# A change to a kernel

A Trainium2 kernel in raw Bass for eight cores. Each change is traced through the code before it is run; then its result is given, and at the end why.

## The inputs

From the reference program:

~~~python
kernel_name = 'mk_seq_preln_d1_jaxref_2048_6dfbfe'
def setup_inputs(seed: int = 0):
    np.random.seed(seed)
    _w = jnp.asarray
    def _L0_attn_setup():
        import jax, jax.numpy as jnp
        import numpy as np
        IN_FEATURES = 2048
        HEAD_NUM = 64
        D = IN_FEATURES // HEAD_NUM
        SCALE = float(np.sqrt(D))
        key = jax.random.key(seed)
        ks = jax.random.split(key, 9)
        F = IN_FEATURES
        x = jax.random.normal(ks[0], (4, 1024, F), dtype=jnp.float32)
        w = lambda k: jax.random.normal(k, (F, F), dtype=jnp.float32) * 0.02
        b = lambda k: jax.random.normal(k, (F,), dtype=jnp.float32) * 0.01
        return {'x': x, 'Wq': w(ks[1]), 'bq': b(ks[2]), 'Wk': w(ks[3]), 'bk': b(ks[4]), 'Wv': w(ks[5]), 'bv': b(ks[6]), 'Wo': w(ks[7]), 'bo': b(ks[8])}
    _L0_attn_in = _L0_attn_setup()
    def _L0_ffn_setup():
        import jax, jax.numpy as jnp
        import numpy as np
        DIM = 2048
        HID = 5632
        ZERO_POINT = 128.0
        def _qlinear(x, wq, scale):
            W = (wq.astype(jnp.float32) - ZERO_POINT) * scale[:, None]
            return jnp.einsum('bsd,hd->bsh', x, W)
        key = jax.random.key(seed)
        ks = jax.random.split(key, 7)
        B, S = (4, 2048)
        sg = jax.random.uniform(ks[1], (HID,)) * (0.02 / np.sqrt(DIM)) + 0.0001
        su = jax.random.uniform(ks[3], (HID,)) * (0.02 / np.sqrt(DIM)) + 0.0001
        sd = jax.random.uniform(ks[5], (DIM,)) * (0.02 / np.sqrt(HID)) + 0.0001
        return {'x': jax.random.normal(ks[0], (B, S, DIM), dtype=jnp.float32), 'wq_gate': jax.random.randint(ks[2], (HID, DIM), 0, 256, dtype=jnp.int32), 's_gate': sg, 'wq_up': jax.random.randint(ks[4], (HID, DIM), 0, 256, dtype=jnp.int32), 's_up': su, 'wq_down': jax.random.randint(ks[6], (DIM, HID), 0, 256, dtype=jnp.int32), 's_down': sd}
    _L0_ffn_in = _L0_ffn_setup()
    _d = {
        "L0_attn_x": _L0_attn_in["x"],
        "L0_attn_Wq": _L0_attn_in["Wq"],
        "L0_attn_bq": _L0_attn_in["bq"],
        "L0_attn_Wk": _L0_attn_in["Wk"],
        "L0_attn_bk": _L0_attn_in["bk"],
        "L0_attn_Wv": _L0_attn_in["Wv"],
        "L0_attn_bv": _L0_attn_in["bv"],
        "L0_attn_Wo": _L0_attn_in["Wo"],
        "L0_attn_bo": _L0_attn_in["bo"],
        "L0_ffn_wq_gate": _L0_ffn_in["wq_gate"],
        "L0_ffn_s_gate": _L0_ffn_in["s_gate"],
        "L0_ffn_wq_up": _L0_ffn_in["wq_up"],
        "L0_ffn_s_up": _L0_ffn_in["s_up"],
        "L0_ffn_wq_down": _L0_ffn_in["wq_down"],
        "L0_ffn_s_down": _L0_ffn_in["s_down"],
    }
    _x0 = _d["L0_attn_x"]
    _d["L0_attn_x"] = jax.random.normal(jax.random.fold_in(jax.random.key(seed), 1), (2, 4096, 2048), dtype=_x0.dtype)
    del _x0
    return _d
~~~

## The kernel

This version passes the check below. Parts that the changes do not touch are left out, as marked.

~~~python
import math
import numpy as np
import concourse.bass as bass
import concourse.mybir as mybir
from concourse.bass_utils import run_bass_kernel_spmd
F32 = mybir.dt.float32
BF16 = mybir.dt.bfloat16
I32 = mybir.dt.int32
AF = mybir.ActivationFunctionType
ALU = mybir.AluOpType
AX = mybir.AxisListType
D = 2048
HID = 5632
NH = 32
NP = 16
TB = 4096
TO = 1024
INVS = 1.0 / math.sqrt(32.0)
EPS = 1e-5
NHC = 44
GRP = 8
NB = 32 * NP
VISIT = (0, 3, 6, 9, 12)
GAPS = [x for x in range(32) if x % 16 not in VISIT]
LATE = 64
def later(p):
    return [(p, "q", 0, ()), (p, "q", 1, ())] + [(p, "k", i, ()) for i in range(8)] + \
           [(p, "v", i, ()) for i in (0, 4, 1, 5, 2, 6, 3, 7)]
PARTS = [
# ... lines 30 to 38 left out
STREAM = [(1, "k", 7, ()), (1, "q", 0, ()), (1, "q", 1, ())]
STREAM += [(1, "v", i, ()) for i in (0, 4, 1, 5, 2, 6, 3, 7)]
STREAM += [g for p in range(2, NP) for g in later(p)]
MAIN = [g for part in PARTS for g in part] + STREAM
VORD = [[i for (p, w, i, _) in MAIN if (p, w) == (x, "v")] for x in range(NP)]
RND = ["QAB", "ABQ"] + ["QAB"] * (NP - 2)
ROUND_AT = {6: (1, "A"), 12: (1, "B"), 19: (1, "Q")}
T_AT = {21: 1}
for _p in range(2, NP):
    ROUND_AT.update({32 * (_p - 1) + _x: (_p, _r) for _x, _r in ((16, "Q"), (25, "A"), (28, "B"))})
    T_AT[32 * (_p - 1) + 30] = _p
SQUARES = {13: (0, (0, 2)), 14: (0, (1, 3)), 24: (1, (0, 2)), 28: (1, (1, 3))}
EVAC = {"q": 4, "k": 2, "v": 1, "n": 1, "t": 1}
HEADN = sum(len(part) for part in PARTS)
FIRST, PER = 16 * 11 - LATE, 16 * 18
def target(b):
    w, k = b // 32, len([x for x in GAPS if x <= b % 32])
    if w == 0:
        return (FIRST * k + 21) // 22
    if w == NP - 1:
        return FIRST + (w - 1) * PER + min(LATE, 8 * k)
    return FIRST + (w - 1) * PER + (PER * k + 21) // 22
def rounds(order):
    return sum(len(sides) for (_, _, _, sides) in order)
def quota(tt):
    if tt < 4:
        return 0
    g = tt // 4 - 1
    count = [16 * len(o) + rounds(o) for o in PARTS]
    return sum(count[:g]) + (count[g] * (tt % 4 + 1) + 3) // 4
GR, BANK, PREV, last = [], [], [], {4: None, 5: None, 6: None, 7: None}
ENDS0, ENDS = [[] for _ in range(33)], [[] for _ in range(NB)]
def ended(group, bank, slot):
    PREV.append(last[bank])
    last[bank] = len(GR)
    GR.append(group)
    BANK.append(bank)
    slot.append(group)
_done = _tt = 0
for _m, (_p, _w, _i, _sides) in enumerate([g for o in PARTS for g in o]):
    for _step in range(16):
        for _r in [_r for (_s, _r) in _sides if _s == _step] + [None]:
            _done += 1
            while _tt < 32 and quota(_tt) < _done:
                _tt += 1
            if _r is not None:
                ended((_p, "t", 0) if _r == "t" else (_p, "n", _r), 4 + (_m + 2) % 4, ENDS0[_tt])
    ended((_p, _w, _i), 4 + _m % 4, ENDS0[_tt])
HEADG = len(GR)
_done = 0
for _b in range(NB):
# ... lines 90 to 92 left out
    if _b in T_AT:
        ended((T_AT[_b], "t", 0), _other, ENDS[_b])
    while _done < target(_b):
        _done += 1
        if _done % 16 == 0:
            _n = _done // 16 - 1
            ended(STREAM[_n][:3], 6 + (HEADN + _n) % 2, ENDS[_b])
GIX = {g: n for n, g in enumerate(GR)}
NG = len(GR)
ON_ACT = [n < HEADG and (p, w) in ((0, "k"), (0, "v"), (1, "k")) for n, (p, w, _) in enumerate(GR)]
EV0, EA0 = [0], [0]
for (_, _w, _), _a in zip(GR, ON_ACT):
    EV0.append(EV0[-1] + (0 if _a else EVAC[_w]))
    EA0.append(EA0[-1] + (EVAC[_w] if _a else 0))
LASTG = [GIX[(p, w, i)] for p in range(NP) for (w, i) in (("q", 1), ("k", 7), ("v", 7))]
FN = list(range(NH - 1)) + [NH + 2, NH + 6]
AHEAD = ((1, 0), (1, 1), (0, 0), (0, 1))
OBANK = [(6, 7, 2, 3), (4, 5, 0, 1), (6, 7, 2, 3), (0, 1, 6, 7), (2, 3, 0, 1), (6, 7, 2, 3), (0, 1, 6, 7),
         (2, 3, 0, 1)]
def aside(b):
    return (60 * len([x for x in GAPS if 17 <= x <= b - 32 * (NP - 1)]) + 10) // 11
XBUF = [g % 6 for g in range(24)] + [0, 1, 3, 4] + [0, 5, 1, 0]
XPREV = [max([h for h in range(g) if XBUF[h] == XBUF[g]], default=None) for g in range(32)]
XTURN = [XBUF[:g + 1].count(XBUF[g]) for g in range(32)]
GROUPS = [list(range(g0, min(g0 + GRP, NHC))) for g0 in range(0, NHC, GRP)]
def build():
    nc = bass.Bass("TRN2", target_bir_lowering=False)
    xb = nc.dram_tensor("xb", [TB, D], F32, kind="ExternalInput")
    wq = nc.dram_tensor("wq", [16, 128, D], F32, kind="ExternalInput")
    wk = nc.dram_tensor("wk", [16, 128, D], F32, kind="ExternalInput")
    wv = nc.dram_tensor("wv", [16, 128, D], F32, kind="ExternalInput")
    wo = nc.dram_tensor("wo", [4, 128, 16 * 512], F32, kind="ExternalInput")
    bq = nc.dram_tensor("bq", [D], F32, kind="ExternalInput")
    bk = nc.dram_tensor("bk", [D], F32, kind="ExternalInput")
    bv = nc.dram_tensor("bv", [D], F32, kind="ExternalInput")
    bo = nc.dram_tensor("bo", [D], F32, kind="ExternalInput")
    wg = nc.dram_tensor("wg", [NHC, D, 128], I32, kind="ExternalInput")
    wu = nc.dram_tensor("wu", [NHC, D, 128], I32, kind="ExternalInput")
    wd = nc.dram_tensor("wd", [NHC, 128, D], I32, kind="ExternalInput")
    sg = nc.dram_tensor("sg", [HID], F32, kind="ExternalInput")
    su = nc.dram_tensor("su", [HID], F32, kind="ExternalInput")
    sd = nc.dram_tensor("sd", [D], F32, kind="ExternalInput")
    out = nc.dram_tensor("out", [TO, D], F32, kind="ExternalOutput")
    WT = {"q": wq, "k": wk, "v": wv}
    featd = nc.dram_tensor("featd", [2, 2, NP, 64, 512], BF16)
    wob = nc.dram_tensor("wob", [4, 128, 16 * 512], BF16)
    PB = 16512
    off = [PB]
    def alloc(name, shape, dtype, at=None):
        a = off[0] if at is None else at
        t = nc.alloc_sbuf_tensor_at(name, shape, dtype, offset=a)
        if at is None:
            per = mybir.dt.size(dtype)
            for s in shape[1:]:
                per *= s
            off[0] = a + ((per + 31) // 32) * 32
        return t
    identb = alloc("identb", [128, 128], BF16)
    identf = alloc("identf", [128, 128], F32)
    onesf = alloc("onesf", [128, 128], F32)
# ... lines 153 to 179 left out
    P_END = off[0]
# ... lines 181 to 183 left out
    FL = R3 + 65536
# ... lines 185 to 192 left out
    sq = [alloc("sq0", [128, 512], BF16), alloc("sq1", [128, 512], BF16)]
    qq[0] = [alloc("qq00", [128, TO], BF16), alloc("qq01", [128, TO], BF16)]
    LA = off[0]
    kk[1] = alloc("kk1", [128, TB], BF16)
    pt = [alloc("pt%d" % i, [128, 2 * TO], BF16) for i in range(4)]
    vv[1] = alloc("vv1", [128, TB], BF16)
    qq[1] = [alloc("qq10", [128, TO], BF16), alloc("qq11", [128, TO], BF16)]
    LB = off[0]
    avs = alloc("avs", [128, 512], F32)
    rcp = alloc("rcp", [128, 512], F32)
    fst = [alloc("fst0", [128, 512], BF16), alloc("fst1", [128, 512], BF16)]
    sq += [alloc("sq2", [128, 512], BF16), alloc("sq3", [128, 512], BF16)]
    assert off[0] <= 229344, off[0]
    XAT = [LA + 8192, LA + 16384, R1 + 98304, R1 + 106496, R1 + 114688, R1 + 122880]
    xst = [alloc("xst%d" % i, [128, D], F32, at=a) for i, a in enumerate(XAT)]
# ... lines 208 to 212 left out
    G1 = FL
    featsT = alloc("featsT", [128, 16 * TO], BF16, at=R2)
    res = alloc("res", [128, 8 * D], F32, at=R3)
    owbf = [alloc("owbf0", [128, 16 * 512], BF16, at=R1),
            alloc("owbf1", [128, 16 * 512], BF16, at=R1 + 16384),
            alloc("owbf2", [128, 16 * 512], BF16, at=G1),
            alloc("owbf3", [128, 16 * 512], BF16, at=G1 + 16384)]
    ln2xT = alloc("ln2xT", [128, 16 * TO], BF16, at=R2)
    ln2st = [alloc("ln2st0", [128, D], BF16, at=LA + 24576),
             alloc("ln2st1", [128, D], BF16, at=LA + 28672)]
    bob = alloc("bob", [128, D], F32, at=R3 + 7 * 8192)
    xlast = alloc("xlast", [128, D], F32, at=LB)
    gub = alloc("gub", [128, GRP * TO], BF16, at=R1)
    wdbA = alloc("wdbA", [128, 4 * D], BF16, at=R1 + 16384)
    wdbB = alloc("wdbB", [128, 4 * D], BF16, at=G1)
    sdb = alloc("sdb", [128, D], F32, at=G1 + 16384)
    wdi = alloc("wdi", [128, D], I32, at=G1 + 24576)
    gsil = alloc("gsil", [128, TO], BF16, at=LA + 32768)
    wgi = [alloc("wgi0", [128, D], I32, at=LA),
           alloc("wgi1", [128, D], I32, at=LA + 24576)]
# ... lines 233 to 235 left out
    wub = alloc("wub", [128, D], BF16, at=LA + 20480)
    assert G1 + 32768 <= LA and LA + 34816 <= LB and LB + 8192 <= 229344
    PSA = nc.alloc_psum_tensor("PSA", [128, 4096], F32)
    def bkf(b, n=1):
        return PSA[:, b * 512:(b + n) * 512]
    def bkb(b, n=1):
        return PSA[:, b * 512:(b + n) * 512].bitcast(BF16)
    ln2x3 = ln2xT.ap().rearrange("p (c t) -> p c t", t=TO)
    fts3 = featsT.ap().rearrange("p (a t) -> p a t", t=TO)
    lnx4 = lnxT.ap().rearrange("p (g i c t) -> p g i c t", g=8, i=4, t=128)
    vch = [t.ap().rearrange("p (c x) -> p c x", x=128) for t in vv]
    spr = spread.ap().rearrange("p (h i s) -> p h i s", h=2, i=3)
    mask2 = mask.ap().rearrange("p (h s) -> p h s", h=2)
    WBUF = {0: wb[0], 1: wb[1], 2: wv0, 3: wb[0], 4: wk1}
    def weight(p, w):
        n = 3 * p + "qkv".index(w)
        return WBUF[n] if n in WBUF else wb[n % 2]
    def wload(p, w):
        n = 3 * p + "qkv".index(w)
        return d_w[n % 5], 16 * (n // 5 + 1)
    def emptied(e, n):
        if ON_ACT[n]:
            e.wait_ge(a_ev, EA0[n + 1])
        else:
            e.wait_ge(v_ev, EV0[n + 1])
    from contextlib import ExitStack
    ctx = ExitStack()
    def sem(name):
        return ctx.enter_context(nc.semaphore(name))
    g_set, g_ident, d_rows, p_rows, a_cols = (sem(n) for n in ("g_set", "g_ident", "d_rows", "p_rows", "a_cols"))
    d_x = [sem("d_x%d" % i) for i in range(6)]
    v_st, v_ag, g_ve, g_rs, g_nm, a_ln = (sem(n) for n in ("v_st", "v_ag", "g_ve", "g_rs", "g_nm", "a_ln"))
    p_lt, v_lt, a_lt = sem("p_lt"), sem("v_lt"), sem("a_lt")
    d_w = [sem("d_w%d" % i) for i in range(5)]
    p_mm, v_ev, a_ev, g_sq = sem("p_mm"), sem("v_ev"), sem("a_ev"), sem("g_sq")
    d_v = [sem("d_v0"), sem("d_v1")]
    v_sp, v_mx, a_nl, a_nr, a_bb = (sem(n) for n in ("v_sp", "v_mx", "a_nl", "a_nr", "a_bb"))
    p_qk, a_ex, p_av, v_av, v_sm, v_rc, v_fn, d_ft = (
        sem(n) for n in ("p_qk", "a_ex", "p_av", "v_av", "v_sm", "v_rc", "v_fn", "d_ft"))
    d_f = [sem("d_f0"), sem("d_f1")]
    d_wc, d_bo, v_bo, p_o, v_o = (sem(n) for n in ("d_wc", "d_bo", "v_bo", "p_o", "v_o"))
    p_pre, v_pre = sem("p_pre"), sem("v_pre")
    d_res = [sem("d_res%d" % i) for i in range(8)]
    d_wo = [sem("d_wo%d" % i) for i in range(4)]
    w_st, w_ag, w_nm, b_lnv, b_rs, b_sh, b_ln, p_l2, v_l2, b_l2 = (
        sem(n) for n in ("w_st", "w_ag", "w_nm", "b_lnv", "b_rs", "b_sh", "b_ln", "p_l2", "v_l2", "b_l2"))
    d_sd, d_dn = sem("d_sd"), sem("d_dn")
    d_g = [sem("d_g0"), sem("d_g1")]
    d_u = [sem("d_u0"), sem("d_u1")]
    a_gw, a_uw, v_dw, p_g, p_u, a_si, v_gu, p_d, v_d, d_out = (
        sem(n) for n in ("a_gw", "a_uw", "v_dw", "p_g", "p_u", "a_si", "v_gu", "p_d", "v_d", "d_out"))
    def sync(e):
        def turn_values(p, g):
            n, s = GIX[(p, "v", g)], VORD[p].index(g) % 2
            emptied(e, n)
            e.dma_start_transpose(out=vch[p % 2][:, 4 * g:4 * g + 4, :],
                                  in_=vts[s][:, :]).then_inc(d_v[s], 16)
        turned = 0
        for g in range(32):
            while turned < 8 and XPREV[g] is not None and 4 * turned + 9 <= XPREV[g]:
                turn_values(0, turned)
                turned += 1
            if XPREV[g] is not None:
                e.wait_ge(a_ln, XPREV[g] + 1)
            e.dma_start(out=xst[XBUF[g]][:, :],
                        in_=xb[g * 128:(g + 1) * 128, :]).then_inc(d_x[XBUF[g]], 16)
        for g in range(turned, 8):
            turn_values(0, g)
        def spill(p, h):
            e.wait_ge(v_fn, FN[2 * p + h + 1])
            e.dma_start(out=featd[h, :, p], in_=fst[h][:, :]).then_inc(d_f[h], 16)
        def load_wo(f):
            e.dma_start(out=owbf[f][:, :], in_=wob[f]).then_inc(d_wo[f], 16)
        for w in range(NP - 1):
            if w >= 1:
                for g in VORD[w][4:]:
                    turn_values(w, g)
                spill(w - 1, 1)
            spill(w, 0)
            for g in VORD[w + 1][:4]:
                turn_values(w + 1, g)
        def load_res(i):
            e.dma_start(out=res[:, i * D:(i + 1) * D] if i < 7 else xlast[:, :],
                        in_=xb[i * 128:(i + 1) * 128, :]).then_inc(d_res[i], 16)
        def load_features(a0, a1):
            for h in range(2):
                for f in range(2):
                    r = 64 * h + 32 * f
                    e.dma_start(out=fts3[r:r + 32, a0:a1, :].rearrange("r a (q t) -> r a q t", q=2),
                                in_=featd[h, f, a0:a1].rearrange(
                                    "a (q r) t -> r a q t", q=2)).then_inc(d_ft, 16)
        w = NP - 1
        late = VORD[w][4:]
        e.wait_ge(d_wc, 256)
        e.wait_ge(p_mm, GIX[(w, "v", 5)] + 1)
        load_wo(0)
        turn_values(w, late[0])
        turn_values(w, late[1])
        spill(w - 1, 1)
        turn_values(w, late[2])
        e.wait_ge(p_mm, GIX[(w, "v", 3)] + 1)
        for h in range(2):
            e.wait_ge(d_f[h], 16 * w)
        load_features(0, 8)
        turn_values(w, late[3])
        load_features(8, w)
        load_wo(1)
        load_res(1)
        load_res(0)
        e.wait_ge(v_ev, EV0[NG])
        e.wait_ge(p_av, 32 * w)
        load_wo(2)
        for s in range(2):
            e.wait_ge(d_v[s], 16 * 4 * NP)
        load_wo(3)
        e.wait_ge(p_mm, NG)
        for i in range(2, 7):
            load_res(i)
        e.wait_ge(v_fn, FN[NH])
        load_res(7)
        e.wait_ge(p_av, NB)
        e.wait_ge(a_ex, 2 * NB)
        for hc in range(NHC):
            if hc == 1:
                e.wait_ge(p_l2, 16)
                e.wait_ge(v_bo, 8)
            if hc >= 2:
                e.wait_ge(a_gw, hc - 1)
            e.dma_start(out=wgi[hc % 2].ap().rearrange("p (c x) -> p c x", x=128),
                        in_=wg[hc].rearrange("(c p) x -> p c x", p=128)).then_inc(d_g[hc % 2], 16)
            if hc >= 2:
                e.wait_ge(a_uw, hc - 1)
            e.dma_start(out=wui[hc % 2].ap().rearrange("p (c x) -> p c x", x=128),
                        in_=wu[hc].rearrange("(c p) x -> p c x", p=128)).then_inc(d_u[hc % 2], 16)
            if hc == 0:
# ... lines 371 to 374 left out
        for i in range(8):
            e.wait_ge(v_d, 16 * (len(GROUPS) - 1) + 2 * i + 2)
            e.dma_start(out=out[i * 128:(i + 1) * 128, :],
                        in_=res[:, i * D:(i + 1) * D]).then_inc(d_out, 16)
        e.wait_ge(d_out, 128)
    def gpsimd(e):
        def load_weight(p, w):
            n = 3 * p + "qkv".index(w)
            if n == 3:
                e.wait_ge(p_mm, LASTG[0] + 1)
            elif n == 5:
                e.wait_ge(p_mm, LASTG[1] + 1)
            elif n == 6:
                e.wait_ge(p_mm, LASTG[3] + 1)
            elif n >= 7:
                e.wait_ge(p_mm, LASTG[n - 2] + 1)
            e.dma_start(out=weight(p, w)[:, :], in_=WT[w][p]).then_inc(wload(p, w)[0], 16)
        def square(p, n, c):
            kind, h = RND[p][n], c // 2
            if kind == "Q":
                emptied(e, GIX[(p, "q", c % 2)])
                src_ = qq[p % 2][h][:, (c % 2) * 512:(c % 2 + 1) * 512]
            else:
                g = c % 2 + 2 * (kind == "B")
                emptied(e, GIX[(p, "k", g)])
# ... lines 400 to 411 left out
        for dst, src in ((ldst[0:16, 0:128], bq), (ldst[32:48, 0:128], bk), (ldst[64:80, 0:128], bv),
                         (lds2[0:44, 0:128], sg), (lds2[64:108, 0:128], su)):
            e.dma_start(out=dst, in_=src.ap().rearrange("(a c) -> a c", c=128)).then_inc(d_rows, 16)
        e.affine_select(out=identb[:, :], in_=identb[:, :], compare_op=ALU.not_equal, fill=1.0,
                        base=0, pattern=[[-1, 128]], channel_multiplier=1).then_inc(g_ident, 1)
# ... lines 417 to 429 left out
        def scale_shift(s):
            k = s % 2
            e.wait_ge(v_ag, s + 1)
            if s >= 2:
                e.wait_ge(g_rs, s - 1)
            e.tensor_scalar(out=vpe[k][:, :], in0=mv[k][:, 1:2], scalar1=EPS, scalar2=None,
                            op0=ALU.add).then_inc(g_ve, 1)
            e.wait_ge(g_ve, s + 1)
            if s >= 2:
                e.wait_ge(a_ln, s - 1)
            e.tensor_tensor(out=rstd[k][:, :], in0=vpe[k][:, :], in1=nhalf[:, :],
                            op=ALU.pow).then_inc(g_rs, 1)
            e.wait_ge(g_rs, s + 1)
            e.tensor_scalar(out=negmr[k][:, :], in0=mv[k][:, 0:1], scalar1=-1.0, scalar2=rstd[k][:, :],
                            op0=ALU.mult, op1=ALU.mult).then_inc(g_nm, 1)
        for s in range(32):
            scale_shift(s)
            if s < 3:
                load_weight(0, "qkv"[s])
            if s == 5:
                load_weight(1, "k")
            if s == 12:
                load_weight(1, "q")
            if s in SQUARES:
                for c in SQUARES[s][1]:
                    square(0, SQUARES[s][0], c)
        for c in (0, 2, 1, 3):
            square(0, 2, c)
        load_weight(1, "v")
        for n in range(3):
            for c in (0, 2, 1, 3):
                square(1, n, c)
        for w in "qk":
            load_weight(2, w)
        for p in range(2, NP):
            load_weight(p, "v")
            for n in range(3):
                for c in (0, 2, 1, 3):
                    square(p, n, c)
                if n < 2 and p < 10:
                    f, a = (p - 2) // 2, 2 * ((p - 2) % 2) + n
                    e.dma_start(out=wob[f][:, a * D:(a + 1) * D],
                                in_=wo[f][:, a * D:(a + 1) * D]).then_inc(d_wc, 16)
            if p + 1 < NP:
                for w in "qk":
                    load_weight(p + 1, w)
        e.wait_ge(p_mm, NG)
        e.dma_start(out=bob[:, :],
                    in_=bo.ap().unsqueeze(0).partition_broadcast(128)).then_inc(d_bo, 16)
        e.wait_ge(p_o, 32)
        e.dma_start(out=sdb[:, :],
                    in_=sd.ap().unsqueeze(0).partition_broadcast(128)).then_inc(d_sd, 16)
    def vector(e):
        def half(p, h, g):
            r, c = (g // 4) * 64, h * 2048 + (g % 4) * 512
            return kk[p % 2][r:r + 64, c:c + 512]
        def empty(p, w, i):
            n = GIX[(p, w, i)]
            ps = bkf(BANK[n])
            e.wait_ge(p_mm, n + 1)
            if w == "q":
                for h in range(2):
                    for r in (0, 64):
                        e.tensor_scalar(out=qq[p % 2][h][r:r + 64, i * 512:(i + 1) * 512],
                                        in0=ps[h * 64:(h + 1) * 64, :],
                                        scalar1=bqs[h * 64:(h + 1) * 64, p:p + 1], scalar2=INVS,
                                        op0=ALU.add, op1=ALU.mult).then_inc(v_ev, 1)
            elif w == "k":
                for h in range(2):
                    e.tensor_scalar(out=half(p, h, i), in0=ps[h * 64:(h + 1) * 64, :],
                                    scalar1=bks[h * 64:(h + 1) * 64, p:p + 1], scalar2=None,
                                    op0=ALU.add).then_inc(v_ev, 1)
            elif w == "v":
                s, k = VORD[p].index(i) % 2, 4 * p + VORD[p].index(i) // 2
                if k >= 1:
                    e.wait_ge(d_v[s], 16 * k)
                e.tensor_scalar(out=vts[s][:, :], in0=ps, scalar1=bvs[:, p:p + 1], scalar2=None,
                                op0=ALU.add).then_inc(v_ev, 1)
            elif w == "n":
                c = "ABQ".index(i)
                if p == 0:
                    e.wait_ge(g_ident, 3)
                elif i == RND[p][0]:
                    e.wait_ge(v_sp, 3 * p)
                    e.wait_ge(p_mm, GIX[(p - 1, "t", 0)] + 1)
                e.reduce_max(out=kqm[:, c:c + 1], in_=ps, axis=AX.X).then_inc(v_ev, 1)
                e.wait_ge(v_ev, EV0[n + 1])
                e.tensor_scalar(out=spr[:, :, c, :], in0=mask2, scalar1=kqm[:, c:c + 1], scalar2=None,
                                op0=ALU.mult).then_inc(v_sp, 1)
            else:
                if p >= 1:
                    e.wait_ge(v_ev, EV0[GIX[(p - 1, "t", 0)] + 1])
                both = ps[:, 0:24].rearrange("p (h x) -> p h x", h=2)
                e.reduce_max(out=kmx[:, :], in_=both[:, :, 0:8], axis=AX.X).then_inc(v_mx, 1)
                e.reduce_max(out=qmx[:, :], in_=both[:, :, 8:12], axis=AX.X).then_inc(v_mx, 1)
                e.wait_ge(v_mx, 2 * p + 2)
                if p >= 1:
                    e.wait_ge(a_nl, p)
                e.tensor_tensor(out=nprod[:, :], in0=kmx[:, :], in1=qmx[:, :],
                                op=ALU.mult).then_inc(v_ev, 1)
        def stats(s):
            e.wait_ge(d_x[XBUF[s]], 16 * XTURN[s])
            if s >= 2:
                e.wait_ge(v_ag, s - 1)
            for i in range(4):
                e.bn_stats(out=stat[s % 2][:, 6 * i:6 * i + 6],
                           in_=xst[XBUF[s]][:, 512 * i:512 * (i + 1)]).then_inc(v_st, 1)
        def mean_variance(s):
            k = s % 2
            e.wait_ge(v_st, 4 * (s + 1))
            if s >= 2:
                e.wait_ge(g_nm, s - 1)
            e.bn_aggr(out=mv[k][:, :], in_=stat[k][:, :]).then_inc(v_ag, 1)
# ... lines 543 to 561 left out
        def copy_out(d):
            e.wait_ge(p_av, 16 * (d + 1))
            if d >= 1:
                e.wait_ge(v_fn, FN[d])
            e.tensor_copy(out=rcp[:, :], in_=bkf(5)).then_inc(v_av, 1)
            e.tensor_copy(out=avs[:, :], in_=bkf(4)).then_inc(v_av, 1)
            e.wait_ge(v_av, 2 * d + 1)
            for r in (0, 64):
                e.tensor_tensor(out=rcp[r:r + 64, :], in0=bkf(5)[64 - r:128 - r, :], in1=rcp[r:r + 64, :],
                                op=ALU.add).then_inc(v_sm, 1)
        def divide(d, k):
            p, h = d // 2, d % 2
            if k < 2:
                r = rcp[:, k * 256:(k + 1) * 256]
                e.wait_ge(v_sm, 2 * (d + 1))
                e.reciprocal(out=r, in_=r).then_inc(v_rc, 1)
                return
            e.wait_ge(v_rc, 2 * (d + 1))
            e.wait_ge(v_av, 2 * (d + 1))
            if p < NP - 1:
                if p >= 1:
                    e.wait_ge(d_f[h], 16 * p)
                e.tensor_tensor(out=fst[h][:, :], in0=avs[:, :], in1=rcp[:, :],
                                op=ALU.mult).then_inc(v_fn, 1)
                return
            for qh in range(2):
                for f in range(2):
                    r, o = 64 * f + 32 * qh, 64 * h + 32 * f
                    e.tensor_tensor(out=featsT[o:o + 32, p * TO + qh * 512:p * TO + (qh + 1) * 512],
                                    in0=avs[r:r + 32, :], in1=rcp[r:r + 32, :],
                                    op=ALU.mult).then_inc(v_fn, 1)
        def add_ahead(n):
            qt, fob = AHEAD[n]
            r = res[:, qt * D + fob * 512:qt * D + (fob + 1) * 512]
            e.wait_ge(d_res[qt], 16)
            e.wait_ge(p_pre, n + 1)
            e.scalar_tensor_tensor(out=r, in0=bkf(6 + n), scalar=0.0, in1=r, op0=ALU.add,
                                   op1=ALU.add).then_inc(v_pre, 1)
        def add_bias(qt):
            r = res[:, qt * D:(qt + 1) * D]
            if qt == 0:
                e.wait_ge(d_bo, 16)
            if qt == 1:
                e.wait_ge(v_pre, 2)
            if qt == 7:
                e.wait_ge(v_bo, 7)
            e.wait_ge(d_res[qt], 16)
            e.tensor_add(r, bob[:, :], xlast[:, :] if qt == 7 else r).then_inc(v_bo, 1)
        for b in range(NB):
            w, x = b // 32, b % 32
            if b >= 16 and b % 16 == 0:
                copy_out(b // 16 - 1)
            for (p, kind, i) in ENDS[b]:
                empty(p, kind, i)
            if b >= 16 and 1 <= b % 16 <= 3:
                divide(b // 16 - 1, b % 16 - 1)
            if w == NP - 1 and x in (21, 26):
                add_ahead((x - 21) // 5)
            if w == NP - 1 and x in (28, 30):
                add_bias((x - 28) // 2)
        copy_out(NH - 1)
        for k in range(3):
            divide(NH - 1, k)
        def keep2(qt):
            e.wait_ge(p_l2, 2 * qt + 1)
            e.tensor_copy(out=ln2x3[:, 0:8, qt * 128:(qt + 1) * 128],
                          in_=bkb(4).rearrange("p (c t) -> p c t", t=128)).then_inc(v_l2, 1)
        def add_projection(qt, fob):
            r = res[:, qt * D + fob * 512:qt * D + (fob + 1) * 512]
            e.wait_ge(p_o, 4 * qt + fob + 1)
            e.scalar_tensor_tensor(out=r, in0=bkf(OBANK[qt][fob]), scalar=0.0, in1=r, op0=ALU.add,
                                   op1=ALU.add).then_inc(v_o, 1)
        for qt in range(2):
# ... lines 635 to 664 left out
        for gi, grp in enumerate(GROUPS):
            for jj, hc in enumerate(grp):
                wslot = (jj % 4) * D
                e.wait_ge(d_dn, 16 * (hc + 1))
                if gi >= 1:
                    e.wait_ge(p_d, 16 * gi)
                else:
                    e.wait_ge(p_o, 32)
                e.scalar_tensor_tensor(out=(wdbA if jj < 4 else wdbB)[:, wslot:wslot + D],
                                       in0=wdi[:, :], scalar=-128.0, in1=sdb[:, :], op0=ALU.add,
                                       op1=ALU.mult).then_inc(v_dw, 1)
# ... lines 676 to 680 left out
            for it in range(16):
# ... lines 682 to 684 left out
                if gi >= 1:
                    e.wait_ge(v_d, (gi - 1) * 16 + it + 1)
                e.scalar_tensor_tensor(out=r, in0=bkf(4 if it % 2 == 0 else 6, 2), scalar=0.0,
                                       in1=r, op0=ALU.add, op1=ALU.add).then_inc(v_d, 1)
    def scalar(e):
        def bias(p):
# ... lines 691 to 700 left out
            if p >= 2:
                e.wait_ge(a_ex, 64 * (p - 1))
            e.activation(out=biasB[p % 2][:, :], in_=nroot[:, :], func=AF.Identity, bias=neg1[:, :],
                         scale=-1.0).then_inc(a_bb, 1)
        def columns():
            e.wait_ge(p_rows, 2)
            e.activation(out=bqs[:, :], in_=bkf(6)[:, 0:16], func=AF.Copy, bias=0.0,
                         scale=INVS).then_inc(a_cols, 1)
            for dst, src in ((bks, bkf(6)[:, 32:48]), (bvs, bkf(6)[:, 64:80]),
                             (sgc, bkf(7)[:, 0:NHC]), (suc, bkf(7)[:, 64:64 + NHC])):
                e.copy(out=dst[:, :], in_=src).then_inc(a_cols, 1)
# ... lines 712 to 714 left out
        def empty(p, w, i):
            n = GIX[(p, w, i)]
            ps = bkf(BANK[n])
            e.wait_ge(p_mm, n + 1)
            if w == "v":
                s, k = VORD[p].index(i) % 2, 4 * p + VORD[p].index(i) // 2
                if k >= 1:
                    e.wait_ge(d_v[s], 16 * k)
                e.activation(out=vts[s][:, :], in_=ps, func=AF.Identity, bias=bvs[:, p:p + 1],
                             scale=1.0).then_inc(a_ev, 1)
            else:
                for h in range(2):
                    r, c = (i // 4) * 64, h * 2048 + (i % 4) * 512
                    e.activation(out=kk[p % 2][r:r + 64, c:c + 512], in_=ps[h * 64:(h + 1) * 64, :],
                                 func=AF.Identity, bias=bks[h * 64:(h + 1) * 64, p:p + 1],
                                 scale=1.0).then_inc(a_ev, 1)
# ... lines 731 to 753 left out
        for b in range(NB):
# ... lines 755 to 757 left out
            for qh in range(2):
                i = 2 * b + qh
                e.wait_ge(p_qk, i + 1)
                if b >= 4:
                    e.wait_ge(p_av, b - 3)
                e.activation(out=pt[b % 4][:, qh * TO:(qh + 1) * TO], in_=bkf(2 * qh, 2), func=AF.Exp,
                             bias=biasB[w % 2][:, x // 16:x // 16 + 1], scale=1.0).then_inc(a_ex, 1)
            if x == 31 and w + 1 < NP:
                bias(w + 1)
        def gate_weight(hc):
            e.wait_ge(d_g[hc % 2], 16 * (hc // 2 + 1))
            if hc >= 1:
                e.wait_ge(p_g, hc)
            e.activation(out=wgb[:, :], in_=wgi[hc % 2][:, :], func=AF.Identity, bias=n128[:, :],
                         scale=1.0).then_inc(a_gw, 1)
        def up_weight(hc):
            e.wait_ge(d_u[hc % 2], 16 * (hc // 2 + 1))
            if hc >= 1:
                e.wait_ge(p_u, hc)
            e.activation(out=wub[:, :], in_=wui[hc % 2][:, :], func=AF.Identity, bias=n128[:, :],
                         scale=1.0).then_inc(a_uw, 1)
        def keep2(qt):
            e.wait_ge(p_l2, 2 * qt + 2)
            e.copy(out=ln2x3[:, 8:16, qt * 128:(qt + 1) * 128],
                   in_=bkb(5).rearrange("p (c t) -> p c t", t=128)).then_inc(b_l2, 1)
# ... lines 783 to 818 left out
    def tensor(e):
        e.wait_ge(g_ident, 2)
        def group(p, w, i):
            n = GIX[(p, w, i)]
            if PREV[n] is not None:
                emptied(e, PREV[n])
            return bkf(BANK[n])
        def norm(p, kind):
            n = RND[p].index(kind)
            ps = group(p, "n", kind)
            e.wait_ge(g_sq, 4 * (3 * p + n + 1))
            if p == 0 and n == 0:
                e.wait_ge(g_set, 14)
            for c in range(4):
                t = e.matmul(ps[32 * c:32 * c + 32, :], halves[:, :], sq[c][:, :], start=True, stop=True)
            t.then_inc(p_mm, 1)
        def spread_maxima(p):
            ps = group(p, "t", 0)
            e.wait_ge(v_sp, 3 * (p + 1))
            e.matmul(ps[:, 0:24], onesf[:, :], spread[:, :], start=True, stop=True).then_inc(p_mm, 1)
        def produce(order, part):
            for (p, w, i, sides) in order:
                ps = group(p, w, i)
                if i == 0:
                    e.wait_ge(*wload(p, w))
                if part is not None:
                    e.wait_ge(v_lt, 4 * (part + 1))
                    e.wait_ge(a_lt, 4 * (part + 1))
                wt = weight(p, w)
                for fi in range(16):
                    for (step, s) in sides:
                        if step == fi and s == "t":
                            spread_maxima(p)
                            yield
# ... lines 853 to 860 left out
                    yield
        def go(gen, count):
            for _ in range(count):
                next(gen, None)
        part = None
        for tt in range(32):
            e.wait_ge(a_ln, tt + 1)
# ... lines 868 to 882 left out
            if tt >= 4:
                g = tt // 4 - 1
                if tt % 4 == 0:
                    part = produce(PARTS[g], g)
                go(part, quota(tt) - quota(tt - 1))
        go(produce(PARTS[7], 7), 16 * len(PARTS[7]) + rounds(PARTS[7]))
        def scores(b):
            w, x = b // 32, b % 32
            h, j = x // 16, x % 16
            if b == 0:
                e.wait_ge(v_lt, 32)
                e.wait_ge(a_lt, 32)
            if x == 0:
                emptied(e, GIX[(w, "k", 7)])
                emptied(e, GIX[(w, "q", 1)])
            for qh in range(2):
                if b >= 1:
                    e.wait_ge(a_ex, 2 * (b - 1) + qh + 1)
                for th in range(2):
                    r = 64 * th
                    c = h * 2048 + j * 128
                    t = e.matmul(bkf(2 * qh + th), kk[w % 2][r:r + 64, c:c + 128],
                                 qq[w % 2][h][r:r + 64, qh * 512:(qh + 1) * 512],
                                 start=True, stop=True)
                t.then_inc(p_qk, 1)
        def weighted(b):
            w, x = b // 32, b % 32
            h, j = x // 16, x % 16
            e.wait_ge(a_ex, 2 * b + 2)
            if h == 0 and j % 4 == 0:
                for g in (j // 4, 4 + j // 4):
                    k = VORD[w].index(g)
                    e.wait_ge(d_v[k % 2], 16 * (4 * w + k // 2 + 1))
            if b == 0:
                e.wait_ge(v_ev, EV0[HEADG])
                e.wait_ge(a_ev, EA0[HEADG])
                e.wait_ge(g_set, 15)
            if j == 0 and b >= 16:
                e.wait_ge(v_av, 2 * (b // 16))
                e.wait_ge(v_sm, 2 * (b // 16))
            for th in range(2):
                c = 128 * (j + 16 * th) + 64 * h
                for qh in range(2):
                    for f in range(2):
                        r = 64 * f + 32 * qh
                        e.matmul(bkf(4)[r:r + 32, :], vv[w % 2][:, c + 32 * f:c + 32 * f + 32],
                                 pt[b % 4][:, qh * TO + th * 512:qh * TO + (th + 1) * 512],
                                 start=(j == 0 and th == 0), stop=(j == 15 and th == 1))
            for qh in range(2):
                for th in range(2):
                    r = 64 * th + 32 * qh
                    t = e.matmul(bkf(5)[r:r + 32, :], ones32[:, :],
                                 pt[b % 4][:, qh * TO + th * 512:qh * TO + (th + 1) * 512],
                                 start=(j == 0), stop=(j == 15))
            t.then_inc(p_av, 1)
        def ahead():
            e.wait_ge(v_ev, EV0[NG])
            for n, (qt, fob) in enumerate(AHEAD):
                e.wait_ge(d_wo[fob], 16)
                if n >= 2:
                    e.wait_ge(v_pre, n - 1)
                for fi in range(15):
                    e.wait_ge(d_ft, 64 if fi < 8 else 128)
                    t = e.matmul(bkf(6 + n % 2), featsT[:, fi * TO + qt * 128:fi * TO + (qt + 1) * 128],
                                 owbf[fob][:, fi * 512:(fi + 1) * 512], start=(fi == 0),
                                 stop=(fi == 14 and n < 2))
                    if fi == 14 and n < 2:
                        t.then_inc(p_pre, 1)
                    yield
        part, first = produce(STREAM, None), ahead()
        through = 0
        for b in range(NB):
            scores(b)
            if b % 16 in VISIT:
                while through < b:
                    weighted(through)
                    through += 1
                if b in ROUND_AT:
                    norm(*ROUND_AT[b])
            else:
                if b in T_AT:
                    spread_maxima(T_AT[b])
                go(part, target(b) - target(b - 1))
                go(first, aside(b) - aside(b - 1))
        while through < NB:
            weighted(through)
            through += 1
        def project(qt, fob, fi, bank):
            return e.matmul(bkf(bank), featsT[:, fi * TO + qt * 128:fi * TO + (qt + 1) * 128],
                            owbf[fob][:, fi * 512:(fi + 1) * 512], start=(fi == 0), stop=(fi == 15))
        def turn2(qt):
            e.wait_ge(b_ln, qt + 1)
            if qt >= 1:
                e.wait_ge(v_l2, qt)
                e.wait_ge(b_l2, qt)
            else:
                e.wait_ge(v_o, 6)
            for hf in range(2):
                for j in range(8):
                    fi = 8 * hf + j
                    t = e.transpose(bkb(4 + hf)[:, j * 128:(j + 1) * 128],
                                    ln2st[qt % 2][:, fi * 128:(fi + 1) * 128], identb[:, :])
                t.then_inc(p_l2, 1)
        e.wait_ge(a_ex, 2 * NB)
        e.wait_ge(d_ft, 128)
        for qt in range(2):
            for fob in (2, 3):
                e.wait_ge(d_wo[fob], 16)
                for fi in range(15):
                    project(qt, fob, fi, OBANK[qt][fob])
        e.wait_ge(v_fn, FN[NH - 1] + 2)
        for fob in range(4):
            project(0, fob, 15, OBANK[0][fob]).then_inc(p_o, 1)
        e.wait_ge(v_av, 2 * NH)
        e.wait_ge(v_sm, 2 * NH)
        e.wait_ge(v_pre, 2)
        for fob in range(2):
            e.matmul(bkf(OBANK[1][fob]), featsT[:, 15 * TO + 128:15 * TO + 256],
                     owbf[fob][:, 15 * 512:16 * 512], start=True, stop=True).then_inc(p_o, 1)
        for fob in (2, 3):
            project(1, fob, 15, OBANK[1][fob]).then_inc(p_o, 1)
        for qt in range(2, 8):
            e.wait_ge(v_fn, FN[NH - 1] + 2 * (qt // 4) + 2)
            for fob in range(4):
                m = 4 * (qt - 2) + fob
                e.wait_ge(v_o, m + 1 if m < 4 else m + 3)
                if (qt, fob) == (3, 2):
                    turn2(1)
                for fi in range(16):
                    t = project(qt, fob, fi, OBANK[qt][fob])
                t.then_inc(p_o, 1)
            turn2(0 if qt == 2 else qt - 1)
        def gate(hc, nh):
            for fi in range(16):
                t = e.matmul(bkf(nh), wgb[:, fi * 128:(fi + 1) * 128],
                             ln2xT[:, fi * TO + nh * 512:fi * TO + (nh + 1) * 512],
                             start=(fi == 0), stop=(fi == 15))
            return t
        def up(hc, nh):
            for fi in range(16):
                t = e.matmul(bkf(2 + nh), wub[:, fi * 128:(fi + 1) * 128],
                             ln2xT[:, fi * TO + nh * 512:fi * TO + (nh + 1) * 512],
                             start=(fi == 0), stop=(fi == 15))
            return t
        e.wait_ge(v_o, 31)
        e.wait_ge(v_l2, 4)
# ... lines 1029 to 1039 left out
        for gi, grp in enumerate(GROUPS):
# ... lines 1041 to 1051 left out
            for it in range(16):
                qt, fh = it // 2, it % 2
                pb = 4 if it % 2 == 0 else 6
                if gi * 16 + it >= 2:
                    e.wait_ge(v_d, gi * 16 + it - 1)
                for jj in range(len(grp)):
                    if it == 0:
                        e.wait_ge(v_gu, grp[jj] + 1)
                        e.wait_ge(v_dw, grp[jj] + 1)
                    wdb = wdbA if jj < 4 else wdbB
                    for nh in range(2):
                        c0 = (jj % 4) * D + fh * 1024 + nh * 512
                        t = e.matmul(bkf(pb + nh),
                                     gub[:, jj * 1024 + qt * 128:jj * 1024 + (qt + 1) * 128],
                                     wdb[:, c0:c0 + 512], start=(jj == 0), stop=(jj == len(grp) - 1))
                t.then_inc(p_d, 1)
    with nc.Block() as blk:
# ... lines 1069 to 1073 left out
    ctx.close()
    return nc
def prep_inputs(L0_attn_x, L0_attn_Wq, L0_attn_bq, L0_attn_Wk, L0_attn_bk,
                L0_attn_Wv, L0_attn_bv, L0_attn_Wo, L0_attn_bo,
# ... lines 1078 to 1081 left out
    def slab16(w):
        return c(np.asarray(w, np.float32).reshape(16, 128, 16, 128).transpose(2, 1, 0, 3).reshape(16, 128, D))
    wo_ = np.asarray(L0_attn_Wo, np.float32).reshape(16, 128, 4, 512)
    shared = {
# ... lines 1086 to 1105 left out
def kernel(**inputs):
    in_maps = prep_inputs(**inputs)
    nc = build()
    res = run_bass_kernel_spmd(nc, in_maps, core_ids=list(range(8)))
    outs = [np.asarray(res.results[i]["out"], dtype=np.float32) for i in range(8)]
    return np.concatenate(outs, axis=0).reshape(2, TB, D)
~~~

## The check

Each version is built for the chip and then run in the instruction-level simulator with its race detector on. The run must end, and the outputs must be finite and agree with the reference within bounds. A version can fail by a data race, a semaphore race, a deadlock, NaN or inf, wrong values, a read of memory that it has not written, or a refusal by the build. The simulator fills memory that was never written with NaN and refuses most reads of bytes that still belong to an earlier tile.

## Change 1, to the kernel above

~~~diff
--- before.py
+++ after.py
@@ -51,13 +51,19 @@
 EVAC = {"q": 4, "k": 2, "v": 1, "n": 1, "t": 1}
 HEADN = sum(len(part) for part in PARTS)
 FIRST, PER = 16 * 11 - LATE, 16 * 18
+PACE0 = {0: 11, 1: 8, 2: 2, 4: 8, 5: 2, 7: 8, 8: 2, 10: 8, 11: 2, 13: 5, 14: 5, 15: 2,
+         17: 8, 18: 2, 20: 8, 21: 2, 23: 8, 24: 2, 26: 8, 27: 2, 29: 4, 30: 4, 31: 1}
+PACE15 = {1: 10, 2: 6, 4: 10, 5: 6, 7: 10, 8: 6, 10: 10, 11: 6}
+ASIDE = {14: 5, 15: 3, 17: 8, 18: 2, 20: 8, 21: 2, 23: 8, 24: 2, 26: 8, 27: 2, 29: 6, 30: 4, 31: 2}
+def upto(pace, x):
+    return sum(n for y, n in pace.items() if y <= x)
 def target(b):
-    w, k = b // 32, len([x for x in GAPS if x <= b % 32])
+    w, x = b // 32, b % 32
     if w == 0:
-        return (FIRST * k + 21) // 22
+        return upto(PACE0, x)
     if w == NP - 1:
-        return FIRST + (w - 1) * PER + min(LATE, 8 * k)
-    return FIRST + (w - 1) * PER + (PER * k + 21) // 22
+        return FIRST + (w - 1) * PER + upto(PACE15, x)
+    return FIRST + (w - 1) * PER + (PER * len([y for y in GAPS if y <= x]) + 21) // 22
 def rounds(order):
     return sum(len(sides) for (_, _, _, sides) in order)
 def quota(tt):
@@ -110,7 +116,8 @@
 OBANK = [(6, 7, 2, 3), (4, 5, 0, 1), (6, 7, 2, 3), (0, 1, 6, 7), (2, 3, 0, 1), (6, 7, 2, 3), (0, 1, 6, 7),
          (2, 3, 0, 1)]
 def aside(b):
-    return (60 * len([x for x in GAPS if 17 <= x <= b - 32 * (NP - 1)]) + 10) // 11
+    return upto(ASIDE, b - 32 * (NP - 1))
+assert upto(PACE0, 31) == FIRST and upto(PACE15, 31) == LATE and upto(ASIDE, 31) == 60
 XBUF = [g % 6 for g in range(24)] + [0, 1, 3, 4] + [0, 5, 1, 0]
 XPREV = [max([h for h in range(g) if XBUF[h] == XBUF[g]], default=None) for g in range(32)]
 XTURN = [XBUF[:g + 1].count(XBUF[g]) for g in range(32)]
@@ -134,7 +141,7 @@
     sd = nc.dram_tensor("sd", [D], F32, kind="ExternalInput")
     out = nc.dram_tensor("out", [TO, D], F32, kind="ExternalOutput")
     WT = {"q": wq, "k": wk, "v": wv}
-    featd = nc.dram_tensor("featd", [2, 2, NP, 64, 512], BF16)
+    featd = nc.dram_tensor("featd", [NP, 128, TO], BF16)
     wob = nc.dram_tensor("wob", [4, 128, 16 * 512], BF16)
     PB = 16512
     off = [PB]
@@ -303,7 +310,10 @@
             turn_values(0, g)
         def spill(p, h):
             e.wait_ge(v_fn, FN[2 * p + h + 1])
-            e.dma_start(out=featd[h, :, p], in_=fst[h][:, :]).then_inc(d_f[h], 16)
+            for f in range(2):
+                r = 64 * h + 32 * f
+                e.dma_start(out=featd[p][r:r + 32, :].rearrange("r (q t) -> q r t", q=2),
+                            in_=fst[h][64 * f:64 * f + 64, :]).then_inc(d_f[h], 16)
         def load_wo(f):
             e.dma_start(out=owbf[f][:, :], in_=wob[f]).then_inc(d_wo[f], 16)
         for w in range(NP - 1):
@@ -318,12 +328,8 @@
             e.dma_start(out=res[:, i * D:(i + 1) * D] if i < 7 else xlast[:, :],
                         in_=xb[i * 128:(i + 1) * 128, :]).then_inc(d_res[i], 16)
         def load_features(a0, a1):
-            for h in range(2):
-                for f in range(2):
-                    r = 64 * h + 32 * f
-                    e.dma_start(out=fts3[r:r + 32, a0:a1, :].rearrange("r a (q t) -> r a q t", q=2),
-                                in_=featd[h, f, a0:a1].rearrange(
-                                    "a (q r) t -> r a q t", q=2)).then_inc(d_ft, 16)
+            e.dma_start(out=fts3[:, a0:a1, :],
+                        in_=featd.ap().rearrange("a p t -> p a t")[:, a0:a1, :]).then_inc(d_ft, 16)
         w = NP - 1
         late = VORD[w][4:]
         e.wait_ge(d_wc, 256)
@@ -331,15 +337,15 @@
         load_wo(0)
         turn_values(w, late[0])
         turn_values(w, late[1])
+        load_wo(1)
         spill(w - 1, 1)
         turn_values(w, late[2])
         e.wait_ge(p_mm, GIX[(w, "v", 3)] + 1)
         for h in range(2):
-            e.wait_ge(d_f[h], 16 * w)
+            e.wait_ge(d_f[h], 32 * w)
         load_features(0, 8)
         turn_values(w, late[3])
         load_features(8, w)
-        load_wo(1)
         load_res(1)
         load_res(0)
         e.wait_ge(v_ev, EV0[NG])
@@ -444,9 +450,9 @@
                             op0=ALU.mult, op1=ALU.mult).then_inc(g_nm, 1)
         for s in range(32):
             scale_shift(s)
-            if s < 3:
-                load_weight(0, "qkv"[s])
-            if s == 5:
+            if s in (2, 4, 5):
+                load_weight(0, "q" if s == 2 else "k" if s == 4 else "v")
+            if s == 8:
                 load_weight(1, "k")
             if s == 12:
                 load_weight(1, "q")
@@ -580,7 +586,7 @@
             e.wait_ge(v_av, 2 * (d + 1))
             if p < NP - 1:
                 if p >= 1:
-                    e.wait_ge(d_f[h], 16 * p)
+                    e.wait_ge(d_f[h], 32 * p)
                 e.tensor_tensor(out=fst[h][:, :], in0=avs[:, :], in1=rcp[:, :],
                                 op=ALU.mult).then_inc(v_fn, 1)
                 return
@@ -615,8 +621,8 @@
                 empty(p, kind, i)
             if b >= 16 and 1 <= b % 16 <= 3:
                 divide(b // 16 - 1, b % 16 - 1)
-            if w == NP - 1 and x in (21, 26):
-                add_ahead((x - 21) // 5)
+            if w == NP - 1 and x in (21, 25):
+                add_ahead((x - 21) // 4)
             if w == NP - 1 and x in (28, 30):
                 add_bias((x - 28) // 2)
         copy_out(NH - 1)
@@ -942,7 +948,7 @@
                 if n >= 2:
                     e.wait_ge(v_pre, n - 1)
                 for fi in range(15):
-                    e.wait_ge(d_ft, 64 if fi < 8 else 128)
+                    e.wait_ge(d_ft, 16 if fi < 8 else 32)
                     t = e.matmul(bkf(6 + n % 2), featsT[:, fi * TO + qt * 128:fi * TO + (qt + 1) * 128],
                                  owbf[fob][:, fi * 512:(fi + 1) * 512], start=(fi == 0),
                                  stop=(fi == 14 and n < 2))
@@ -953,7 +959,7 @@
         through = 0
         for b in range(NB):
             scores(b)
-            if b % 16 in VISIT:
+            if b >= 1 and b % 16 in VISIT:
                 while through < b:
                     weighted(through)
                     through += 1
@@ -962,7 +968,7 @@
             else:
                 if b in T_AT:
                     spread_maxima(T_AT[b])
-                go(part, target(b) - target(b - 1))
+                go(part, target(b) - (target(b - 1) if b >= 1 else 0))
                 go(first, aside(b) - aside(b - 1))
         while through < NB:
             weighted(through)
@@ -984,7 +990,7 @@
                                     ln2st[qt % 2][:, fi * 128:(fi + 1) * 128], identb[:, :])
                 t.then_inc(p_l2, 1)
         e.wait_ge(a_ex, 2 * NB)
-        e.wait_ge(d_ft, 128)
+        e.wait_ge(d_ft, 32)
         for qt in range(2):
             for fob in (2, 3):
                 e.wait_ge(d_wo[fob], 16)
~~~

### Trace

1. Hunks in order.
- `PACE0`, `PACE15`, `ASIDE`, `target`: new pacing of the STREAM matmuls in windows 0 and 15; this moves `ENDS`, and possibly `GIX`, `PREV`.
- `aside`, new assert: pacing of `ahead()` on banks 6, 7.
- `featd`: shape `[NP, 128, TO]`.
- `spill`: two DMAs, each adding 16 to `d_f[h]`.
- `load_features`: one DMA, adding 16 to `d_ft` instead of 64.
- `load_wo(1)` moved earlier (`owbf[1]` at R1+16384); `d_f` wait becomes `32 * w`.
- gpsimd: weight loads at s = 2, 4, 5, 8.
- `divide`: `d_f` wait becomes `32 * p`.
- `add_ahead` at x = 21, 25.
- `ahead`: `d_ft` waits 16 and 32.
- Tensor loop: b = 0 takes the `else` branch.
- Final `d_ft` wait becomes 32.

2. Does the assert hold? PACE0: 11+10+10+10+10+12 = 63 up to x = 15, then 10·4+9 = 49, total 112 = 176−64. PACE15: 4·16 = 64. ASIDE: 8+40+12 = 60. All keys are in GAPS except key 0, which the `b >= 1` guard sends to `go(part, target(0))`, giving 11. At b = 32, `target` is 112 = `target(31)`. At b = 480 it is FIRST+14·PER = `target(479)`. The counts are continuous and the build passes here.

3. Window 0 group ends. Cumulative 16, 32, 48, 64, 80, 96, 112 were reached at x = 4, 8, 13, 17, 21, 26, 30 before (k = 3 gives (336+21)//22 = 16 at x = 4). They are now reached at x = 1 (19), 5 (31 is short, so x = 7 with 39), 10 (49), 17 (71), 20 (81), 26 (101), 31 (112). The rounds sit at 6, 12, 19 and "t" at 21. The interleaving is k7, A(6), q0, q1, B(12), v0, Q(19), v4, t(21), whereas q1 used to end after B. `GIX` and `PREV` are derived from the same `target`, so the counts follow. Round Q needs q1 emptied, which ends at 10, before 19. The choice of `_other` is in lines left out.

4. Window 15 stream. PACE15 cumulative: 10, 16 (x=2), 26, 32 (x=5), 42, 48 (x=8), 58, 64 (x=11). The last four groups are v2, v6, v3, v7. The old ends were x = 2, 5, 8, 11 (8k for k = 2, 4, 6, 8), so the ends are identical. `weighted(12)` needs v3 and v7 turned and runs at the visit x = 16, after they end.

5. Does `ahead()` starting at x = 14 deadlock? It waits for `v_ev >= EV0[NG]` (vector empties v7 at x = 11), `d_wo[0]`, `d_wo[1]` and `d_ft`. On sync, `load_features(0, 8)` follows `p_mm >= GIX[v3]+1` (x = 8) and `d_f[h] >= 480`. `spill(14, 1)` waits for `FN[30]`, from `divide(29, 2)` at x = 3. `load_features(8, 15)` follows `turn_values(15, v7)`. None of these needs tensor work past x = 11. Cumulative ASIDE: 5, 8, 16 (x=17), 18, 26, 28, 36 (x=23), 38, 46 (x=26). Step 31 (n = 2) at x = 23 waits for `v_pre >= 1`, given by `add_ahead(0)` at vector x = 21, which needs `p_pre >= 1` from x = 17. Step 46 (n = 3) at x = 26 waits for `v_pre >= 2`, given at vector x = 25 with `p_pre >= 2` from x = 23; `(25-21)//4 = 1`. Vector's `copy_out(30)` at x = 16 needs `p_av >= 496`, produced at the tensor visit x = 16. No cycle forms.

6. Does the earlier `load_wo(1)` overwrite live bytes at R1+16384? Its covering waits are now `p_mm >= GIX[(15,"v",5)]+1` and `emptied` of v2 and v6. Before, it also followed `p_mm` of v3 and `emptied` of v7. `load_wo(0)` follows v5 and `load_features` into R2 follows v3, which suggests `lnxT` lies under R1 in token groups of 16 KiB (4·16·128·2 bytes). The v order 0, 4, 1, 5, 2, 6, 3, 7 reads group 1 last before v5. The allocation of `lnxT` is left out, so this place rests on that reading and gives no printed fault.

7. Layout of `featd`. `fst[h]` rows are `64*f + 32*qh` onward (the `r` of `weighted`). The source is partitions 64f..64f+63, 512 columns. The destination is `q r t` over rows `64*h+32*f` onward, which is [2, 32, 512] with q = qh. Element order matches. `load_features` maps `featd[a, p, t]` to `fts3[p, a, t]`, the layout that `divide` writes directly for p = 15. Rows 0..127 of `featd[0..14]` are all written before the read, by both h and both f. The strided view is on the DRAM side, and the SBUF side keeps partitions in dim 0.

8. `d_f` counts. Each spill adds 32. `divide` for p waits for `32 * p`: p = 1 gives 32, p = 14 gives 448. The next spill on that h waits for `v_fn` of this very `divide`, so no later increment can fill the count. Sync waits for 480 = 32·15 after the last spill. Both waits sit on full totals.

9. `d_ft`: what meets `e.wait_ge(d_ft, 16 ...)`? Two DMAs increment it, `load_features(0, 8)` and `load_features(8, w)`. Between them sync has only `turn_values(w, late[3])`, that is `emptied(e, n)` on `v_ev` and a transpose DMA. There is no wait on `d_ft`. The Trainium skill, DMA: Bandwidth & Descriptors, states that with two DMAs in flight on one semaphore a wait can pass on the later one's early engine completions, and that HWDGE completion is not FIFO per issuing engine. So a wait for 16 is safe if the first load is known complete before the second is issued.

10. Resolving this against the passing code, which waited for 64 of 128 with the same sync order. There `ahead()` began at x = 17, and the same chain applies: nothing on the path to `emptied(v7)` observes `d_ft`. Tensor's first `d_ft` wait comes after `v_ev >= EV0[NG]`, so it cannot order the first load before the second. The structure is therefore unchanged: batch one, an unrelated wait, batch two, and a wait at the midpoint. The passing version shows that this check accepts a midpoint count on one sync queue. The transfer shape has changed, though. Both new DMAs span 128 partitions on the SBUF side and 128 on the DRAM view's slowest dim, so each uses all 16 engines, one increment per engine. By the skill page's warning, 16 can be made of a mix from both loads, so the suspicion stays open in principle. It is weakened by the strongly ordered semaphore write per engine and by the same pattern having passed with 32-row transfers.

11. Delayed weight loads. `load_weight(0,"q")` now follows `scale_shift(2)`, k follows 4, v follows 5, and (1,k) follows 8. `produce` waits on `wload` at `i == 0`. Part 0 runs at tt = 4..7. `scale_shift(s)` needs `a_ln >= s-1` and `v_ag >= s+1`; `xst` has six buffers and `a_ln` for s ≤ 4 needs tensor at most through earlier transposes. If (1,k) is in part 0, tensor at tt ≤ 7 waits on `scale_shift(8)`, which needs `a_ln >= 7`; whether scalar reaches that depends on `PARTS` and scalar lines that are left out. For n < 5 except 3 the loads carry no waits and go to separate buffers. n = 4 uses `d_w[4]` with value 16, unchanged.

12. b = 0: `produce(STREAM)` starts k7 of p = 1 after `scores(0)`. `group` waits on `emptied(PREV)`. The skipped `while through < 0` loop was empty, and 0 is not in `ROUND_AT`. `aside(0) - aside(-1)` is 0.

13. Banks 6 and 7 in `ahead`: n = 0 starts after `v_ev >= EV0[NG]`. n = 2 and 3 restart their banks after `v_pre`. `OBANK[0]` = (6, 7, ...) continues them with fi = 15: n = 2 is (0,0) on bank 6 and n = 3 is (0,1) on bank 7, unchanged.

14. Weighing. No fault is certain from the printed lines. The open risks are the midpoint wait on `d_ft` (a possible semaphore race, same form as before), the early `load_wo(1)` over unseen memory, and a possible deadlock from the later weight loads. The riskiest new access is the write of `owbf[1]`, closed by `e.wait_ge(p_mm, GIX[(w, "v", 5)] + 1)` if group 1 lies beneath it. The forecast is that the version passes.

Verdict before the run: it passes the check (chance of passing: 66 in 100).

### Result

The version failed with a semaphore race.

~~~text
SemaphoreRace: PE (I-24233) waits for semaphore $143 d_ft >= 16, which can be met by SP (I-553) (incremented it to 16) and also by SP (I-556) (incremented it to 32): on hardware the wait may pass after either.
~~~

## Trying a fix

Step 9 found it: PE I-24233 is `ahead()`'s `d_ft >= 16`, SP I-553 and I-556 the two `load_features` DMAs, reaching 16 and 32. The second must be ordered after the first's count; a sync wait before it does this without holding back `late[3]`'s turn.

~~~diff
--- before.py
+++ after.py
@@ -346,4 +346,5 @@
         load_features(0, 8)
         turn_values(w, late[3])
+        e.wait_ge(d_ft, 16)
         load_features(8, w)
         load_res(1)
~~~

The second load is issued only after sync has seen 16, so its increments are ordered after those that the tensor wait counts; 32 stays the total. No deadlock follows: the first load is already issued, and its completion needs no later instruction. The `d_f` totals are guarded by `v_fn`. What remains is a hidden fault later in window 15, above all in the memory under the earlier `load_wo(1)`. Chance of passing: 86 in 100.

The patched version passed the check.

The run confirms that `e.wait_ge(d_ft, 16)` on sync closes the race; the patched version was not run on a chip. The patch cures the fault. The cause's "must be ordered after" is too strong: ordering the second load after the tensor wait, or a semaphore for each load, would also do. The patch gives up the overlap of the two loads, and `load_res(1)` and all later sync DMAs wait too. The early `load_wo(1)` and the later weight loads passed only together with the rest.

## Why change 1 failed

The rule is from the Trainium skill, DMA: Bandwidth & Descriptors: with two DMAs in flight on one semaphore, a wait for less than their total can pass before the first has landed, because the later one's early engine completions fill the count. Without the patch, a chip could read rows of `featsT` that have not landed (not run).

Before the change, `ahead()` began at x = 17. By then the visit at x = 16 had run `weighted` for j = 12, which waits for `d_v[1]` >= 1024, the transpose of v7 issued after the first load on the same queue. That likely protected the midpoint wait in the check. `ASIDE` starts at x = 14, before that wait.

The trace in hindsight. Step 9 stated the fault, and step 10 played it down with "The structure is therefore unchanged". It noted the old start at x = 17 but never compared the tensor waits before the first `d_ft` wait in the two versions. The visit at x = 12 runs `weighted` only through j = 11, so the `d_v` wait for v7 falls at x = 16: before the old start, after the new one at x = 14.

Step 10 also called the suspicion "weakened by the strongly ordered semaphore write per engine". That write orders one engine only; a fast engine can post for both loads while a slow one has posted nothing. Closing on "the same pattern having passed" was no proof. Step 14 repeated the error with "same form as before".

Step 3 miscounted the old group ends. `(FIRST * k + 21) // 22` puts them at x = 4, 10, 14, 18, 23, 27, 31, not 4, 8, 13, 17, 21, 26, 30.

To carry over. When two DMAs share a semaphore and a wait takes less than their total, treat it as a race unless the printed code orders the second DMA's increments after that wait or after the increments that it counts, or the waiting engine already knows the first DMA complete. When a pacing change moves such a wait earlier, list the waits that preceded it on that engine before and after the change.
